# A change to a kernel

A Trainium2 kernel in raw Bass. Each change is traced through the code before it is run; then its result is given, and at the end why.

## The inputs

From the reference program:

~~~python
kernel_name = 'mk_xattn_ffn_d1_seqx_r8_7d802f'
~~~

The reference program's inputs, by name, type and shape:

~~~text
x: float32 [8, 56, 128]
ctx_768: float32 [8, 1500, 96]
L0_xattn_Wq: float32 [128, 512]
L0_xattn_Wk: float32 [96, 512]
L0_xattn_Wv: float32 [96, 512]
L0_xattn_Wout: float32 [512, 128]
L0_xattn_bout: float32 [128]
L0_ffn_clip_x: float32 [1]
L0_ffn_clip_down: float32 [1]
L0_ffn_w_gate: float32 [352, 128]
L0_ffn_w_up: float32 [352, 128]
L0_ffn_w_down: float32 [128, 352]
~~~

## The kernel

This version passes the check below. Parts that the changes do not touch are left out, as marked.

~~~python
import concourse.bass as bass
from concourse import mybir
from contextlib import ExitStack
F32 = mybir.dt.float32
F32R = mybir.dt.float32r
BF16 = mybir.dt.bfloat16
ACT = mybir.ActivationFunctionType
ALU = mybir.AluOpType
AX = mybir.AxisListType
B, S, D = 8, 56, 128
M, C = 1500, 96
H, DH = 8, 64
F = 352
KT = 125
T = M // KT
HQ = H * S
G = 4
GQ = HQ // G
MC = 500
NM = M // MC
CHUNKS = G * NM
PAIRS = B // 2
TOK = 2 * S
ALLTOK = B * S
LAG = 3
NATIVE = (2, 5, 8, 11)
SPLIT = tuple(t for t in range(T) if t not in NATIVE)
# ... lines 28 to 35 stand in the diff
QMAX = 127.0
ROUND = 1.5 * 2.0 ** 23
HALVES = [slice(0, ALLTOK // 2), slice(ALLTOK // 2, ALLTOK)]
FT = [(0, 128), (128, 128), (256, 96)]
def chunks_at(b, t):
# ... lines 41 to 44 left out
    if b == 0:
        return [(1, c) for c in range(sum(FIRST_CHUNK_PLAN[:t]), sum(FIRST_CHUNK_PLAN[:t + 1]))]
# ... lines 47 to 54 stand in the diff
            return stack.enter_context(nc.sbuf_tensor(name, shape, dt))
        def ps(name, cols=512, dt=F32):
            return stack.enter_context(nc.psum_tensor(name, [128, cols], dt))
        def sem(name):
# ... lines 59 to 70 stand in the diff
        stats = sb("stats", [TOK, PAIRS, 6])
        mv = sb("mv", [TOK, PAIRS, 2])
        rstd = sb("rstd", [TOK, PAIRS])
        veps = sb("veps", [TOK, PAIRS])
        nt = sb("nt", [TOK, PAIRS])
        minus_half = sb("minus_half", [TOK, PAIRS])
        xn = sb("xn", [TOK, PAIRS, D])
        xnT = sb("xnT", [D, ALLTOK])
# ... lines 79 to 83 left out
        q_hi = sb("q_hi", [C + 1, B, HQ], F32R)
        q_lo = sb("q_lo", [C, B, HQ], F32R)
        ctxT_in = [sb(f"ctxT_in{p}", [C, M]) for p in range(2)]
        ctxT_hi = [sb(f"ctxT_hi{p}", [C + 1, M], F32R) for p in range(3)]
        ctxT_lo = [sb(f"ctxT_lo{p}", [C, M], F32R) for p in range(2)]
        ctx_in = [sb(f"ctx_in{p}", [KT, NS, C]) for p in range(2)]
        ctx_hi = [sb(f"ctx_hi{p}", [KT, NS, D], F32R) for p in range(2)]
        ctx_lo = [sb(f"ctx_lo{p}", [KT, NS, C], F32R) for p in range(2)]
        ctx_nat = [sb(f"ctx_nat{p}", [KT, NN, D]) for p in range(2)]
        chunk_max = sb("chunk_max", [GQ, G, NM])
        maxima = [sb(f"maxima{p}", [GQ, G]) for p in range(2)]
        e_full = sb("e_full", [KT, RING, HQ])
# ... lines 96 to 100 left out
        attn = sb("attn", [C, H, 2, S])
# ... lines 102 to 124 left out
        ht1, ht2 = sb("ht1", [128, 3, ALLTOK]), sb("ht2", [128, 3, ALLTOK], BF16)
        hq = sb("hq", [128, 3, ALLTOK], BF16)
        x1T, y = sb("x1T", [D, ALLTOK]), sb("y", [D, ALLTOK])
# ... lines 128 to 148 stand in the diff
            xhT_made x1T_made x1T_copied xmax3_step xmax_step xmax_spread xscale_made x_raised x_quantised
            gate_made up_made up2_made silu_made h_made last_h_made h_step hmax_ready hmax_spread hs_made
# ... lines 151 to 156 stand in the diff
        norm_half = [sem(f"norm_half{k}") for k in range(2)]
        max_moved = [sem(f"max_moved{p}") for p in range(2)]
        block = stack.enter_context(nc.Block())
# ... lines 160 to 167 stand in the diff
            if b == 0:
# ... lines 169 to 174 stand in the diff
                sp.dma_start(ctxT_in[b % 2][:, :], ctxT_d[b, :, :]).then_inc(ctxT_loaded[b % 2], 16)
            def load_ctx(b):
                sp.dma_start(ctx_in[b % 2][:, :, :].rearrange("k t c -> k (t c)"), ctx_d[b, :, 0:NS * C])\
                    .then_inc(ctx_loaded[b % 2], 16)
            def load_nat(b):
# ... lines 180 to 197 stand in the diff
            sp.dma_start(wu[0:96, 2, :], wu_d[256:F, :]).then_inc(s.ffn_loaded, 16)
            sp.dma_start(wd[:, :], wd_d).then_inc(s.ffn_loaded, 16)
            wait_ctxT_lo(sp, 0)
            load_ctxT(2)
            sp.wait_ge(s.ctx_lo_made, 2)
# ... lines 203 to 219 left out
        def _(pool):
            pool.memset(ident[:, :], 0.0).then_inc(s.ident_made, 1)
            pool.wait_ge(s.ident_made, 1)
            pool.memset(minus_half[:, :], -0.5).then_inc(s.consts_made, 1)
            pool.wait_ge(s.consts_made, 1)
# ... lines 225 to 256 stand in the diff
                                   q_hi[0:C, 1:B, h * S:(h + 1) * S], ALU.subtract).then_inc(s.q_lo_made, 1)
            for n in range(T * B):
                b, t = divmod(n, T)
                if t in SPLIT:
                    k = n % RING
# ... lines 262 to 267 stand in the diff
                        .then_inc(s.pow2_made, 1)
            pool.wait_ge(s.veps2_made, PAIRS)
            pool.tensor_tensor(rstd2[:, :], veps2[:, :], minus_half[:, 0:1], ALU.pow).then_inc(s.pow2_made, 1)
            pool.wait_ge(s.silu_made, 3)
            pool.wait_ge(s.up2_made, 1)
            for cols in HALVES:
                pool.tensor_tensor(hh[0:96, 2, cols], silu[0:96, 2, cols], up2[:, cols], ALU.mult)\
                    .then_inc(s.last_h_made, 1)
        @block.scalar
# ... lines 277 to 325 stand in the diff
                    .then_inc(s.ctxT_hi_made, 1)
            def split_ctx_hi(b, k):
                if k == 0:
                    act.wait_ge(ctx_loaded[b % 2], 16 * (b // 2 + 1))
                    if b >= 2:
                        act.wait_ge(s.pv_done, T * (b - 1))
                tiles = slice(k * HALF_S, (k + 1) * HALF_S)
                act.activation(ctx_hi[b % 2][:, tiles, 0:C], ctx_in[b % 2][:, tiles, :], ACT.Copy)\
                    .then_inc(s.ctx_hi_made, 1)
# ... lines 335 to 346 stand in the diff
                if t in SPLIT:
                    act.activation(e_hi[:, k, :], p_s[n % 2][0:KT, 0:HQ], ACT.Exp, scale=SCALE)\
# ... lines 349 to 378 left out
            for f, (f0, fn) in enumerate(FT):
                act.wait_ge(s.gate_made, f + 1)
                act.activation(silu[0:fn, f, :], g_banks[f][0:fn, 0:ALLTOK], ACT.Silu,
                               scale=xscale[0:fn, f:f + 1]).then_inc(s.silu_made, 1)
# ... lines 383 to 391 left out
        def _(dve):
            dve.memset(filler[:, :], 0.0).then_inc(s.filler_made, 1)
            dve.memset(warm[:, :], 0.0).then_inc(s.warm_made, 1)
            dve.memset(hmax[:, :], 0.0)
# ... lines 396 to 421 stand in the diff
                    dve.wait_ge(s.scored, T * (b - 1))
                dve.tensor_tensor(ctxT_lo[b % 2][:, key_piece(k)], ctxT_in[b % 2][:, key_piece(k)],
                                  ctxT_hi[b % 3][0:C, key_piece(k)], ALU.subtract).then_inc(s.ctxT_lo_made, 1)
            def split_ctx_lo(b, k):
                if b == 0:
                    dve.wait_ge(s.first_ctx_hi_made, 1)
                else:
                    dve.wait_ge(s.ctx_hi_made, 2 * (b - 1) + k + 1)
                if k == 0 and b >= 2:
                    dve.wait_ge(s.pv_done, T * (b - 1))
                tiles = slice(k * HALF_S, (k + 1) * HALF_S)
                dve.tensor_tensor(ctx_lo[b % 2][:, tiles, :], ctx_in[b % 2][:, tiles, :], ctx_hi[b % 2][:, tiles, 0:C],
                                  ALU.subtract).then_inc(s.ctx_lo_made, 1)
            def chunk(b, c):
                dve.wait_ge(s.max_scored, CHUNKS * b + c + 1)
# ... lines 437 to 458 stand in the diff
                    dve.wait_ge(s.pv_done, T * b + T)
                    dve.transpose(den_t[:, :], p_o[par][C:128, 0:HQ]).then_inc(s.norm_step, 1)
                elif step == 1:
                    dve.wait_ge(s.norm_step, done + 1)
# ... lines 463 to 477 left out
            def normalise_last():
# ... lines 479 to 492 left out
                def rows(k, cols, blocks, heads):
# ... lines 494 to 496 left out
                def scale(k, cols, blocks, heads):
# ... lines 498 to 510 left out
                rows(*halves[1])
                scale(*halves[1])
# ... lines 513 to 518 stand in the diff
                elif step == 1:
                    dve.wait_ge(s.x1_made, p + 1)
                    dve.bn_stats(stats2[:, :], x1_now[:, :]).then_inc(s.ln2_step, 1)
# ... lines 522 to 538 left out
            def quantise_weights():
# ... lines 540 to 559 left out
                for n, (w, q, r, cols) in enumerate(jobs):
                    dve.wait_ge(s.w_step2, 1 + n)
                    dve.tensor_scalar(q, wt2[0:w.shape[0], cols], -QMAX - 1, None, ALU.max)\
# ... lines 563 to 584 stand in the diff
                        split_ctx_lo(b + 1, (t - 5) // 2)
                    if b % 2 == 0 and b and t >= T - 3:
                        for step in ((0,), (1,), (2, 3))[t - (T - 3)]:
# ... lines 588 to 644 left out
            for k, cols in enumerate(HALVES):
                dve.wait_ge(s.last_h_made, k + 1)
                last = largest(2 + k, 2, cols)
# ... lines 648 to 674 left out
            for k, cols in enumerate(HALVES):
                dve.wait_ge(s.y_made, k + 1)
                dve.scalar_tensor_tensor(y[:, cols], y_banks[k][:, 0:ALLTOK // 2], hs[:, 0:1], x1T[:, cols],
                                         ALU.mult, ALU.add).then_inc(s.y_step, 1)
        @block.tensor
        def _(pe):
            def busy(n, bank):
                for _ in range(n):
# ... lines 683 to 709 stand in the diff
                b, t = divmod(n, T)
                if t == 0:
# ... lines 712 to 717 stand in the diff
                o = p_s[n % 2][0:KT, 0:HQ]
                pe.matmul(o, ctxT_lo[b % 2][:, keys], q_hi[0:C, b, :], start=True, stop=False)
                pe.matmul(o, ctxT_hi[b % 3][0:C, keys], q_lo[:, b, :], start=False, stop=False)
                if t == 0:
                    pe.wait_ge(max_moved[b % 2], 16 * G * (b // 2 + 1))
                pe.matmul(o, ctxT_hi[b % 3][:, keys], q_hi[:, b, :], start=False, stop=True).then_inc(s.scored, 1)
            def weighted(n):
# ... lines 725 to 734 stand in the diff
                        pe.wait_ge(nat_loaded[b % 2], 16 * (b // 2 + 1))
# ... lines 736 to 747 left out
                pe.wait_ge(s.lo_made, splits_before(n) + 1)
                pe.matmul(o[:, 0:HQ], ctx_hi[b % 2][:, j, :], e_lo[:, k, :], start=False, stop=(t == T - 1),
                          skip_group_check=True).then_inc(s.pv_done, 1)
# ... lines 751 to 773 stand in the diff
                for f, (f0, fn) in enumerate(FT):
                    if k < 2:
                        last = pe.transpose(o[:, f0:f0 + fn], (wg_q, wu_q)[k][0:fn, f, :], ident16[0:fn, 0:fn])
                    else:
# ... lines 778 to 833 stand in the diff
                weighted(n)
# ... lines 835 to 871 left out
            for f, (f0, fn) in enumerate(FT):
                pe.wait_ge(s.h_quantised, f + 1)
                for k, cols in enumerate(HALVES):
                    last = pe.matmul(y_banks[k][:, 0:ALLTOK // 2], wdT[0:fn, f, :], hq[0:fn, f, cols],
# ... lines 876 to 878 left out
def newton(dve, r, t, v, step, n):
    dve.tensor_tensor(t, r, r, ALU.mult).then_inc(step, 1)
    dve.wait_ge(step, n + 1)
    dve.tensor_tensor(t, t, v, ALU.mult).then_inc(step, 1)
    dve.wait_ge(step, n + 2)
    dve.scalar_tensor_tensor(r, t, 3.0, r, ALU.subtract, ALU.mult).then_inc(step, 1)
    dve.wait_ge(step, n + 3)
def kernel(x, ctx_768, L0_xattn_Wq, L0_xattn_Wk, L0_xattn_Wv, L0_xattn_Wout, L0_xattn_bout,
# ... lines 887 to 892 left out
    arrays = {
# ... lines 894 to 906 stand in the diff
    nc = bacc.Bacc("TRN2", target_bir_lowering=False, num_devices=1)
    args = [nc.dram_tensor(k, v.shape, mybir.dt.from_np(v.dtype), kind="ExternalInput").ap() for k, v in arrays.items()]
    out = nc.dram_tensor("out_d", (D, ALLTOK), F32, kind="ExternalOutput").ap()
# ... lines 910 to 913 left out
~~~

## The check

Each version is built for the chip and then run in the instruction-level simulator with its race detector on. The run must end, and the outputs must be finite and agree with the reference within bounds. A version can fail by a data race, a semaphore race, a deadlock, NaN or inf, wrong values, a read of memory that it has not written, or a refusal by the build. The simulator fills memory that was never written with NaN and refuses most reads of bytes that still belong to an earlier tile.

## Change 1, to the kernel above

~~~diff
--- before.py
+++ after.py
@@ -28,8 +28,8 @@
 NS, NN = len(SPLIT), len(NATIVE)
 HALF_S = NS // 2
 FIRST_CHUNK_PLAN = (0, 1, 1, 1, 1, 1, 1, 2, 2, 2)
-FIRST_QUERY_PLAN = (1, 2, 2, 3)
-DVE_HEADS = 2
+FULL_HEADS = 3
+HP = H // 2
 RING = 4
 SCALE = DH ** -0.5
 EPS = 1e-5
@@ -47,8 +47,7 @@
     return [(b + 1, t + 2)]
 def splits_before(n):
     return NS * (n // T) + sum(t < n % T for t in SPLIT)
-def program(nc, x_d, ctxT_d, ctx_d, wqT_d, wkT_d, wvT_d, wout_d, bout_d, clipx_d, clipd_d,
-            wg_d, wu_d, wd_d, out_d):
+def program(nc, x_d, ctxT_d, ctx_d, wqT_d, wkT_d, wvT_d, wout_d, misc_d, wg_d, wu_d, wd_d, out_d):
     stack = ExitStack()
     with stack:
         def sb(name, shape, dt=F32):
@@ -59,12 +58,11 @@
             return stack.enter_context(nc.semaphore(name))
         ident = sb("ident", [128, 128])
         ident16 = sb("ident16", [128, 128], BF16)
-        wqT, wkT = sb("wqT", [DH, H, D]), sb("wkT", [DH, H, C])
-        wvT, wout = sb("wvT", [DH, H, C]), sb("wout", [DH, H, D])
-        wqk = sb("wqk", [D, H, C])
-        wvo = sb("wvo", [C, H, D])
-        bout = sb("bout", [TOK, D])
-        clips = sb("clips", [128, 2])
+        wqT, wkT = sb("wqT", [2 * DH, HP, D]), sb("wkT", [2 * DH, HP, C])
+        wvT, wout = sb("wvT", [2 * DH, HP, C]), sb("wout", [2 * DH, HP, D])
+        wqk = sb("wqk", [D, 2, HP, C])
+        wvo = sb("wvo", [C, 2, HP, D])
+        misc = sb("misc", [128, D + 2])
         sig127 = sb("sig127", [128, 2])
         x_in = sb("x_in", [TOK, PAIRS, D])
         xb = sb("xb", [TOK, PAIRS, D])
@@ -128,21 +126,26 @@
         warm = sb("warm", [1, 2])
         filler = sb("filler", [128, 1], BF16)
         q_full = [buf[0:C, j, S:ALLTOK] for buf in (silu, hh, ht1) for j in range(3)]
-        p_s = [ps(f"p_s{i}") for i in range(2)]
+        p_sw = ps("p_sw", 2 * 512)
         p_m = ps("p_m", NM * 512)
-        p_o = [ps(f"p_o{i}") for i in range(2)]
-        p_x = ps("p_x")
+        p_n = ps("p_n", NM * 512)
+        p_s = [p_sw[:, 512 * i:512 * i + 512] for i in range(2)]
         p_mb = [p_m[:, 512 * i:512 * i + 512] for i in range(NM)]
-        q_banks = [p_s[0], p_s[1], p_o[0], p_o[1]]
+        p_nb = [p_n[:, 512 * i:512 * i + 512] for i in range(NM)]
+        p_o, p_x = p_nb[0:2], p_nb[2]
+        q_banks = [p_s[0], p_s[1], p_s[0], p_s[1], p_mb[0], p_mb[1], p_x, p_o[1]]
+        qk_banks = [p_s, p_nb[0:2]]
+        first_q = [p_s[0][0:C, 0:GQ], p_s[1][0:C, 0:GQ], p_x[0:C, 0:GQ], p_x[0:C, GQ:2 * GQ]]
+        row_banks = [p_mb[2], p_mb[2], p_mb[2], p_o[0]]
         g_banks = [p_s[0], p_s[1], p_x]
         u_banks = p_mb
         xh_banks = [p_o[0], p_s[1]]
         y_banks = [p_o[0], p_o[1]]
         names = """
-            x_loaded qk_loaded vo_loaded bias_loaded ffn_loaded filler_made warm_made ident_made consts_made ones_made
-            ln_step pow_made xn_made xnT_made xnT_copied wqk_made wqk_copied wvo_made wvo_copied clip_exp clip_step
-            first_q_made first_q_hi_made first_q_full_made first_ctxT_hi_made first_ctxT_lo_made first_ctx_hi_made first_q_lo_made q_made q_hi_made q_full_made q_lo_made
-            last_q_lo_made row_made ctxT_hi_made ctxT_lo_made ctx_hi_made ctx_lo_made
+            x0_loaded x_loaded vo_loaded misc_loaded ffn_loaded filler_made warm_made ident_made consts_made ones_made
+            ln_step ln0_step pow_made xn_made xnT_made xnT_copied wqk_made wqk_copied wvo_made wvo_copied clip_exp clip_step
+            first_q_made first_q_hi_made first_q_full_made ctxT0_hi_made ctxT0_rest_made ctxT1_hi_made first_ctxT_lo_made first_ctx_hi_made
+            first_q_lo_made first_max_made xb_made q_made q_hi_made q_full_made q_lo_made last_q_lo_made row_made ctxT_hi_made ctxT_lo_made ctx_hi_made ctx_lo_made
             max_scored chunk_max_made max_made scored exp_made lo_made pv_done norm_step attn_made last_attn_made
             projected x1_made x1_kept ln2_step veps2_made pow2_made x_centred xh_made
             w_step w_step2 w_quantised wT_made wT_copied
@@ -151,6 +154,8 @@
             h_step2 h_raised h_quantised y_made y_step out_stored""".split()
         sems = {n: sem(n) for n in names}
         s = type("Sems", (), sems)
+        qk_loaded = [sem(f"qk_loaded{k}") for k in range(2)]
+        first_ctxT_loaded = [sem(f"first_ctxT_loaded{k}") for k in range(NM)]
         ctxT_loaded = [sem(f"ctxT_loaded{p}") for p in range(2)]
         ctx_loaded = [sem(f"ctx_loaded{p}") for p in range(2)]
         nat_loaded = [sem(f"nat_loaded{p}") for p in range(2)]
@@ -160,8 +165,12 @@
         def key_piece(k):
             return slice(k * MC, (k + 1) * MC)
         def wait_ctxT_hi(eng, b, k):
-            if b < 2:
-                eng.wait_ge(s.first_ctxT_hi_made, b + 1)
+            if b == 0 and k == 0:
+                eng.wait_ge(s.ctxT0_hi_made, 1)
+            elif b == 0:
+                eng.wait_ge(s.ctxT0_rest_made, k)
+            elif b == 1:
+                eng.wait_ge(s.ctxT1_hi_made, k + 1)
             else:
                 eng.wait_ge(s.ctxT_hi_made, NM * (b - 2) + k + 1)
         def wait_ctxT_lo(eng, b):
@@ -169,6 +178,11 @@
                 eng.wait_ge(s.first_ctxT_lo_made, 1)
             else:
                 eng.wait_ge(s.ctxT_lo_made, NM * b)
+        def wait_ctxT_in(eng, b):
+            if b % 2:
+                eng.wait_ge(ctxT_loaded[1], 16 * (b // 2 + 1))
+            else:
+                eng.wait_ge(ctxT_loaded[0], 16 * (b // 2))
         @block.sync
         def _(sp):
             def load_ctxT(b):
@@ -180,18 +194,22 @@
                 sp.dma_start(ctx_nat[b % 2][:, :, 0:C],
                              ctx_d[b, :, NS * C:T * C].rearrange("k (t c) -> k t c", c=C)).then_inc(nat_loaded[b % 2], 16)
             def move_max(b, g):
-                sp.wait_ge(s.max_made, G * b + g + 1)
+                sp.wait_ge(s.max_made, G * (b - 1) + g + 1)
                 sp.dma_start(q_hi[C:C + 1, b, g * GQ:(g + 1) * GQ].bitcast(F32),
                              maxima[b % 2][:, g:g + 1]).then_inc(max_moved[b % 2], 16)
-            sp.dma_start(x_in[:, :, :], x_d).then_inc(s.x_loaded, 16)
-            sp.dma_start(wqT[:, :, :], wqT_d).then_inc(s.qk_loaded, 16)
-            load_ctxT(0)
-            sp.wait_ge(s.qk_loaded, 32)
-            load_ctxT(1)
+            sp.dma_start(x_in[:, 0, :], x_d[:, 0, :]).then_inc(s.x0_loaded, 16)
+            sp.dma_start(wqT[:, 0:2, :], wqT_d[:, 0:2, :]).then_inc(qk_loaded[0], 16)
+            sp.dma_start(x_in[:, 1:PAIRS, :], x_d[:, 1:PAIRS, :]).then_inc(s.x_loaded, 16)
+            for k in range(NM):
+                sp.dma_start(ctxT_in[0][:, key_piece(k)], ctxT_d[0, :, key_piece(k)]).then_inc(first_ctxT_loaded[k], 16)
             load_ctx(0)
             load_nat(0)
+            load_ctxT(1)
             load_ctx(1)
             load_nat(1)
+            sp.dma_start(wvT[:, :, :], wvT_d).then_inc(s.vo_loaded, 16)
+            sp.dma_start(wout[:, :, :], wout_d).then_inc(s.vo_loaded, 16)
+            sp.dma_start(misc[:, :], misc_d).then_inc(s.misc_loaded, 16)
             sp.dma_start(wg[:, 0:2, :], wg_d[0:256, :].rearrange("(t p) h -> p t h", p=128)).then_inc(s.ffn_loaded, 16)
             sp.dma_start(wg[0:96, 2, :], wg_d[256:F, :]).then_inc(s.ffn_loaded, 16)
             sp.dma_start(wu[:, 0:2, :], wu_d[0:256, :].rearrange("(t p) h -> p t h", p=128)).then_inc(s.ffn_loaded, 16)
@@ -225,32 +243,35 @@
             pool.affine_select(out=ident[:, :], in_=ident[:, :], compare_op=ALU.not_equal, fill=1.0,
                                base=0, pattern=[[-1, 128]], channel_multiplier=1).then_inc(s.ident_made, 1)
             pool.wait_ge(s.ident_made, 2)
-            pool.tensor_copy(ident16[:, :], ident[:, :]).then_inc(s.ident_made, 1)
-            pool.wait_ge(s.ident_made, 3)
             pool.memset(ctxT_hi[0][C:C + 1, :].bitcast(F32), -1.0).then_inc(s.ones_made, 1)
             pool.wait_ge(s.ones_made, 1)
+            pool.wait_ge(s.ln0_step, 3)
+            pool.tensor_tensor(rstd[:, 0:1], veps[:, 0:1], minus_half[:, 0:1], ALU.pow).then_inc(s.pow_made, 1)
+            pool.wait_ge(s.pow_made, 1)
             pool.memset(ctx_hi[0][:, :, C:D].bitcast(F32), 1.0).then_inc(s.ones_made, 1)
             pool.wait_ge(s.ones_made, 2)
+            pool.wait_ge(s.ln_step, 3)
+            pool.tensor_tensor(rstd[:, 1:PAIRS], veps[:, 1:PAIRS], minus_half[:, 1:PAIRS], ALU.pow)\
+                .then_inc(s.pow_made, 1)
+            pool.wait_ge(s.pow_made, 2)
             pool.memset(ctx_nat[0][:, :, C:D], 1.0).then_inc(s.ones_made, 1)
             pool.wait_ge(s.ones_made, 3)
-            pool.wait_ge(s.ln_step, 3)
-            pool.tensor_tensor(rstd[:, :], veps[:, :], minus_half[:, :], ALU.pow).then_inc(s.pow_made, 1)
-            pool.wait_ge(s.pow_made, 1)
+            for k in range(1, NM):
+                pool.wait_ge(first_ctxT_loaded[k], 16)
+                pool.tensor_copy(ctxT_hi[0][0:C, key_piece(k)], ctxT_in[0][:, key_piece(k)]).then_inc(s.ctxT0_rest_made, 1)
+                pool.wait_ge(s.ctxT0_rest_made, k)
+            pool.wait_ge(s.ctxT0_hi_made, 1)
+            pool.tensor_tensor(ctxT_lo[0][:, :], ctxT_in[0][:, :], ctxT_hi[0][0:C, :], ALU.subtract)\
+                .then_inc(s.first_ctxT_lo_made, 1)
+            pool.wait_ge(s.first_q_full_made, 3)
+            pool.tensor_tensor(q_lo[:, 0, :], e_full[0:C, 0, :], q_hi[0:C, 0, :], ALU.subtract)\
+                .then_inc(s.first_q_lo_made, 1)
+            pool.wait_ge(ctx_loaded[0], 16)
+            pool.tensor_copy(ctx_hi[0][:, :, 0:C], ctx_in[0][:, :, :]).then_inc(s.first_ctx_hi_made, 1)
+            pool.wait_ge(s.first_ctx_hi_made, 1)
             pool.memset(ctxT_hi[1][C:C + 1, :].bitcast(F32), -1.0).then_inc(s.ones_made, 1)
             pool.wait_ge(s.ones_made, 4)
-            pool.memset(ctx_hi[1][:, :, C:D].bitcast(F32), 1.0).then_inc(s.ones_made, 1)
-            pool.wait_ge(s.ones_made, 5)
-            pool.memset(ctx_nat[1][:, :, C:D], 1.0).then_inc(s.ones_made, 1)
-            pool.wait_ge(s.ones_made, 6)
-            pool.memset(ctxT_hi[2][C:C + 1, :].bitcast(F32), -1.0).then_inc(s.ones_made, 1)
-            pool.wait_ge(s.ones_made, 7)
-            wait_ctxT_hi(pool, 0, 0)
-            pool.tensor_tensor(ctxT_lo[0][:, :], ctxT_in[0][:, :], ctxT_hi[0][0:C, :], ALU.subtract)\
-                .then_inc(s.first_ctxT_lo_made, 1)
-            pool.wait_ge(s.first_q_full_made, G)
-            pool.tensor_tensor(q_lo[:, 0, :], e_full[0:C, 0, :], q_hi[0:C, 0, :], ALU.subtract)\
-                .then_inc(s.first_q_lo_made, 1)
-            for h in range(H - DVE_HEADS):
+            for h in range(FULL_HEADS):
                 pool.wait_ge(s.q_full_made, h + 1)
                 pool.tensor_tensor(q_lo[:, 1:B, h * S:(h + 1) * S],
                                    q_full[h].rearrange("p (b i) -> p b i", i=S),
@@ -262,6 +283,25 @@
                     pool.wait_ge(s.exp_made, 2 * n + 2)
                     pool.tensor_tensor(e_lo[:, k, :], e_full[:, k, :], e_hi[:, k, :], ALU.subtract)\
                         .then_inc(s.lo_made, 1)
+                if n == 4:
+                    pool.wait_ge(s.lo_made, splits_before(n + 1))
+                    pool.memset(ctx_hi[1][:, :, C:D].bitcast(F32), 1.0).then_inc(s.ones_made, 1)
+                    pool.wait_ge(s.ones_made, 5)
+                    pool.memset(ctx_nat[1][:, :, C:D], 1.0).then_inc(s.ones_made, 1)
+                    pool.wait_ge(s.ones_made, 6)
+                if n == 7:
+                    pool.wait_ge(s.lo_made, splits_before(n + 1))
+                    pool.memset(ctxT_hi[2][C:C + 1, :].bitcast(F32), -1.0).then_inc(s.ones_made, 1)
+                    pool.wait_ge(s.ones_made, 7)
+                if n == T + 2:
+                    pool.wait_ge(s.misc_loaded, 16)
+                    pool.tensor_tensor(xb[:, :, :], x_in[:, :, :],
+                                       misc[0:TOK, 0:D].unsqueeze(1).to_broadcast([TOK, PAIRS, D]), ALU.add)\
+                        .then_inc(s.xb_made, 1)
+                    pool.wait_ge(s.xb_made, 1)
+                if n == T + 5:
+                    pool.tensor_copy(ident16[:, :], ident[:, :]).then_inc(s.ident_made, 1)
+                    pool.wait_ge(s.ident_made, 3)
                 if b % 2 and b >= 3 and t == 1:
                     pool.wait_ge(s.veps2_made, (b - 1) // 2)
                     pool.tensor_tensor(rstd2[:, :], veps2[:, :], minus_half[:, 0:1], ALU.pow)\
@@ -277,49 +317,49 @@
         def _(act):
             act.wait_ge(s.warm_made, 1)
             act.activation(warm[:, :], warm[:, :], ACT.Exp)
-            act.dma_start(wkT[:, :, :], wkT_d).then_inc(s.qk_loaded, 16)
-            act.dma_start(clips[:, 0:1], clipx_d).then_inc(s.bias_loaded, 16)
-            act.dma_start(clips[:, 1:2], clipd_d).then_inc(s.bias_loaded, 16)
-            act.dma_start(bout[:, :], bout_d).then_inc(s.bias_loaded, 16)
-            act.dma_start(wvT[:, :, :], wvT_d).then_inc(s.vo_loaded, 16)
-            act.dma_start(wout[:, :, :], wout_d).then_inc(s.vo_loaded, 16)
+            act.dma_start(wkT[:, 0:2, :], wkT_d[:, 0:2, :]).then_inc(qk_loaded[0], 16)
+            act.dma_start(wkT[:, 2:HP, :], wkT_d[:, 2:HP, :]).then_inc(qk_loaded[1], 16)
+            act.dma_start(wqT[:, 2:HP, :], wqT_d[:, 2:HP, :]).then_inc(qk_loaded[1], 16)
             for k in range(2):
                 act.wait_ge(s.wqk_made, k + 1)
-                act.activation(wqk[:, 4 * k:4 * k + 4, :],
-                               p_mb[k][:, 0:4 * C].rearrange("p (h c) -> p h c", c=C), ACT.Copy)\
+                act.activation(wqk[:, :, 2 * k:2 * k + 2, :].rearrange("d k j c -> d k (j c)"),
+                               (p_sw, p_n)[k][:, 0:1024].rearrange("d (k c) -> d k c", k=2)[:, :, 0:2 * C], ACT.Copy)\
                     .then_inc(s.wqk_copied, 1)
                 if k == 0:
                     act.wait_ge(s.xnT_made, 1)
                     act.activation(xnT[:, 0:TOK], p_mb[2][:, 0:TOK], ACT.Copy, scale=-0.5).then_inc(s.xnT_copied, 1)
-            for g in range(G):
+            for g in range(2):
                 act.wait_ge(s.first_q_made, g + 1)
-                act.activation(q_hi[0:C, 0, g * GQ:(g + 1) * GQ], q_banks[g][0:C, 0:GQ], ACT.Copy)\
-                    .then_inc(s.first_q_hi_made, 1)
+                act.activation(q_hi[0:C, 0, g * GQ:(g + 1) * GQ], first_q[g], ACT.Copy).then_inc(s.first_q_hi_made, 1)
+            act.wait_ge(s.first_q_made, G)
+            act.activation(q_hi[0:C, 0, 2 * GQ:HQ], p_x[0:C, 0:2 * GQ], ACT.Copy).then_inc(s.first_q_hi_made, 2)
+            act.activation(e_full[0:C, 0, 2 * GQ:HQ], p_x[0:C, 0:2 * GQ], ACT.Copy).then_inc(s.first_q_full_made, 1)
+            for g in range(2):
+                act.activation(e_full[0:C, 0, g * GQ:(g + 1) * GQ], first_q[g], ACT.Copy)\
+                    .then_inc(s.first_q_full_made, 1)
             act.wait_ge(s.xnT_made, 2)
-            act.activation(xnT[:, TOK:ALLTOK], p_x[:, TOK:ALLTOK], ACT.Copy, scale=-0.5).then_inc(s.xnT_copied, 1)
-            for g in range(G):
-                act.activation(e_full[0:C, 0, g * GQ:(g + 1) * GQ], q_banks[g][0:C, 0:GQ], ACT.Copy)\
-                    .then_inc(s.first_q_full_made, 1)
-            act.wait_ge(s.bias_loaded, 48)
-            act.activation(sig127[:, :], clips[:, :], ACT.Exp, scale=-1.0).then_inc(s.clip_exp, 1)
+            act.activation(xnT[:, TOK:ALLTOK], p_s[1][:, 0:ALLTOK - TOK], ACT.Copy, scale=-0.5).then_inc(s.xnT_copied, 1)
             def row_copy(k, cols):
                 act.wait_ge(s.row_made, k + 1)
-                act.activation(q_hi[C:C + 1, 0, cols], p_x[C:C + 1, cols], ACT.Copy)\
+                act.activation(q_hi[C:C + 1, 0, cols], row_banks[3 * k][C:C + 1, cols], ACT.Copy)\
                     .then_inc(max_moved[0], 8 * G)
-            for h in range(H):
-                q_psum = q_banks[h % 4][0:C, S:ALLTOK]
-                if h == H - DVE_HEADS - 1:
-                    row_copy(0, slice(0, 3 * GQ))
-                if h == H - DVE_HEADS:
-                    row_copy(1, slice(3 * GQ, HQ))
+            def split_q(h):
+                q_psum = q_banks[h][0:C, S:ALLTOK]
                 act.wait_ge(s.q_made, h + 1)
                 act.activation(q_hi[0:C, 1:B, h * S:(h + 1) * S], q_psum.rearrange("p (b i) -> p b i", i=S), ACT.Copy)\
                     .then_inc(s.q_hi_made, 1)
-                if h < H - DVE_HEADS:
+                if h < FULL_HEADS:
                     act.activation(q_full[h], q_psum, ACT.Copy).then_inc(s.q_full_made, 1)
+            for h in range(3):
+                split_q(h)
+            row_copy(0, slice(0, 3 * GQ))
+            split_q(3)
+            row_copy(1, slice(3 * GQ, HQ))
+            split_q(4)
+            split_q(5)
             def split_ctxT_hi(b, k):
                 if k == 0:
-                    act.wait_ge(ctxT_loaded[b % 2], 16 * (b // 2 + 1))
+                    wait_ctxT_in(act, b)
                     if b >= 3:
                         act.wait_ge(s.scored, T * (b - 2))
                 act.activation(ctxT_hi[b % 3][0:C, key_piece(k)], ctxT_in[b % 2][:, key_piece(k)], ACT.Copy)\
@@ -335,12 +375,16 @@
             for n in range(T * B):
                 b, t = divmod(n, T)
                 k = n % RING
-                if b == 0 and t in (2, 6):
-                    part = t // 4
-                    act.wait_ge(s.wvo_made, part + 1)
-                    act.activation(wvo[:, 4 * part:4 * part + 4, :],
-                                   p_x[0:C, 0:4 * D].rearrange("p (h c) -> p h c", c=D), ACT.Copy)\
-                        .then_inc(s.wvo_copied, 1)
+                if b == 0 and t in (1, 2):
+                    split_q(5 + t)
+                if b == 1 and t == T - 1:
+                    act.wait_ge(s.wvo_made, 1)
+                    for k, bank in enumerate((p_o[0], p_x)):
+                        act.activation(wvo[:, k, :, :], bank[0:C, 0:HP * D].rearrange("p (j c) -> p j c", c=D), ACT.Copy)\
+                            .then_inc(s.wvo_copied, 1)
+                if b == 1 and t == 2:
+                    act.wait_ge(s.misc_loaded, 16)
+                    act.activation(sig127[:, :], misc[:, D:D + 2], ACT.Exp, scale=-1.0).then_inc(s.clip_exp, 1)
                 act.wait_ge(s.scored, n + 1)
                 if n >= RING:
                     act.wait_ge(s.pv_done, n - RING + 1)
@@ -396,26 +440,55 @@
             dve.memset(rounding[:, 0:1], ROUND)
             dve.memset(rounding[:, 1:2], QMAX + 1 - ROUND)
             dve.memset(wmax[:, :], 1.0).then_inc(s.w_step, 1)
+            dve.wait_ge(s.x0_loaded, 16)
+            dve.bn_stats(stats[:, 0, :], x_in[:, 0, :]).then_inc(s.ln0_step, 1)
+            dve.wait_ge(s.ln0_step, 1)
+            dve.bn_aggr(mv[:, 0, :], stats[:, 0, :]).then_inc(s.ln0_step, 1)
+            dve.wait_ge(s.ln0_step, 2)
+            dve.tensor_scalar(veps[:, 0:1], mv[:, 0, 1:2], EPS, None, ALU.add).then_inc(s.ln0_step, 1)
             dve.wait_ge(s.x_loaded, 16)
-            for p in range(PAIRS):
+            for p in range(1, PAIRS):
                 last = dve.bn_stats(stats[:, p, :], x_in[:, p, :])
             last.then_inc(s.ln_step, 1)
+            dve.wait_ge(s.ln0_step, 3)
+            dve.wait_ge(s.pow_made, 1)
+            dve.scalar_tensor_tensor(nt[:, 0:1], rstd[:, 0:1], rstd[:, 0:1], veps[:, 0:1], ALU.mult, ALU.mult)\
+                .then_inc(s.ln0_step, 1)
+            dve.wait_ge(s.ln0_step, 4)
+            dve.scalar_tensor_tensor(rstd[:, 0:1], nt[:, 0:1], 3.0, rstd[:, 0:1], ALU.subtract, ALU.mult)\
+                .then_inc(s.ln0_step, 1)
+            dve.wait_ge(s.ln0_step, 5)
+            def centre(p):
+                dve.tensor_scalar(xn[:, p, :], x_in[:, p, :], mv[:, p, 0:1], rstd[:, p:p + 1],
+                                  ALU.subtract, ALU.mult).then_inc(s.xn_made, 1)
+            centre(0)
             dve.wait_ge(s.ln_step, 1)
-            for p in range(PAIRS):
+            for p in range(1, PAIRS):
                 last = dve.bn_aggr(mv[:, p, :], stats[:, p, :])
             last.then_inc(s.ln_step, 1)
             dve.wait_ge(s.ln_step, 2)
-            dve.tensor_scalar(veps[:, :], mv[:, :, 1], EPS, None, ALU.add).then_inc(s.ln_step, 1)
+            dve.tensor_scalar(veps[:, 1:PAIRS], mv[:, 1:PAIRS, 1], EPS, None, ALU.add).then_inc(s.ln_step, 1)
+            dve.wait_ge(first_ctxT_loaded[0], 16)
+            dve.tensor_copy(ctxT_hi[0][0:C, key_piece(0)], ctxT_in[0][:, key_piece(0)]).then_inc(s.ctxT0_hi_made, 1)
             dve.wait_ge(s.ln_step, 3)
-            dve.wait_ge(s.pow_made, 1)
-            newton(dve, rstd[:, :], nt[:, :], veps[:, :], s.ln_step, 3)
-            for p in range(PAIRS):
-                dve.tensor_scalar(xn[:, p, :], x_in[:, p, :], mv[:, p, 0:1], rstd[:, p:p + 1],
-                                  ALU.subtract, ALU.mult).then_inc(s.xn_made, 1)
-            def first_ctxT_hi(b):
-                dve.wait_ge(ctxT_loaded[b], 16)
-                dve.tensor_copy(ctxT_hi[b][0:C, :], ctxT_in[b][:, :]).then_inc(s.first_ctxT_hi_made, 1)
-            first_ctxT_hi(0)
+            dve.wait_ge(s.pow_made, 2)
+            newton(dve, rstd[:, 1:PAIRS], nt[:, 1:PAIRS], veps[:, 1:PAIRS], s.ln_step, 3)
+            for p in range(1, PAIRS):
+                centre(p)
+            def ctxT1_hi(k):
+                if k == 0:
+                    dve.wait_ge(ctxT_loaded[1], 16)
+                dve.tensor_copy(ctxT_hi[1][0:C, key_piece(k)], ctxT_in[1][:, key_piece(k)]).then_inc(s.ctxT1_hi_made, 1)
+            def first_max(g):
+                dve.wait_ge(s.max_scored, NM * (g + 1))
+                banks = (p_m, p_n)[g % 2][0:GQ, :].rearrange("p (k c) -> p k c", k=NM)
+                dve.reduce_max(maxima[0][:, g:g + 1], banks[:, :, 0:MC], AX.XY).then_inc(s.first_max_made, 1)
+            def split_q_lo(h):
+                dve.wait_ge(s.q_hi_made, h + 1)
+                heads_q = slice(h * S, (h + 1) * S)
+                dve.tensor_tensor(q_lo[:, 1:B, heads_q],
+                                  q_banks[h][0:C, S:ALLTOK].rearrange("p (b i) -> p b i", i=S),
+                                  q_hi[0:C, 1:B, heads_q], ALU.subtract).then_inc(s.last_q_lo_made, 1)
             def split_ctxT_lo(b, k):
                 wait_ctxT_hi(dve, b, k)
                 if k == 0 and b >= 2:
@@ -437,22 +510,10 @@
                 dve.reduce_max(chunk_max[:, c // NM, c % NM:c % NM + 1], p_mb[c % NM][0:GQ, 0:MC], AX.X)\
                     .then_inc(s.chunk_max_made, 1)
             def group(b, g):
-                dve.wait_ge(s.chunk_max_made, CHUNKS * b + NM * g + NM)
+                dve.wait_ge(s.chunk_max_made, CHUNKS * (b - 1) + NM * g + NM)
                 dve.reduce_max(maxima[b % 2][:, g:g + 1], chunk_max[:, g, :], AX.X).then_inc(s.max_made, 1)
-            for c in range(CHUNKS):
-                chunk(0, c)
-                if c >= NM and c % NM == 0:
-                    group(0, c // NM - 1)
-            group(0, G - 1)
-            first_ctxT_hi(1)
-            dve.wait_ge(ctx_loaded[0], 16)
-            dve.tensor_copy(ctx_hi[0][:, :, 0:C], ctx_in[0][:, :, :]).then_inc(s.first_ctx_hi_made, 1)
-            for h in range(H - DVE_HEADS, H):
-                dve.wait_ge(s.q_hi_made, h + 1)
-                heads_q = slice(h * S, (h + 1) * S)
-                dve.tensor_tensor(q_lo[:, 1:B, heads_q],
-                                  q_banks[h % 4][0:C, S:ALLTOK].rearrange("p (b i) -> p b i", i=S),
-                                  q_hi[0:C, 1:B, heads_q], ALU.subtract).then_inc(s.last_q_lo_made, 1)
+            for g in range(G):
+                first_max(g)
             def normalise(b, par, step):
                 done = 5 * b
                 if step == 0:
@@ -513,6 +574,8 @@
             def residual(p, step, last=False):
                 if step == 0:
                     dve.wait_ge(s.projected, p + 1)
+                    if p == 0:
+                        dve.wait_ge(s.xb_made, 1)
                     dve.tensor_tensor(x1_now[:, :], p_x[0:TOK, 0:D],
                                       xb[:, p, :], ALU.add)\
                         .then_inc(s.x1_made, 1)
@@ -563,22 +626,32 @@
                         .then_inc(s.w_quantised, 1)
             for b in range(B):
                 if b == 0:
+                    split_q_lo(3)
+                    split_q_lo(4)
+                    split_q_lo(5)
+                    ctxT1_hi(0)
                     split_ctx_lo(0, 0)
-                    split_ctx_lo(0, 1)
-                    dve.wait_ge(s.bias_loaded, 48)
-                    dve.tensor_tensor(xb[:, :, :], x_in[:, :, :],
-                                      bout[:, :].unsqueeze(1).to_broadcast([TOK, PAIRS, D]), ALU.add)
-                    dve.wait_ge(s.clip_exp, 1)
-                    dve.tensor_scalar(sig127[:, :], sig127[:, :], 1.0, QMAX, ALU.add, ALU.mult)\
-                        .then_inc(s.clip_step, 1)
-                    dve.wait_ge(s.clip_step, 1)
-                    dve.reciprocal(sig127[:, :], sig127[:, :])
                 for t in range(T):
                     at = chunks_at(b, t)
                     for nb, c in at:
                         chunk(nb, c)
-                    if t <= 2 and b + 1 < B:
+                    if b == 0 and t in (1, 2):
+                        ctxT1_hi(t)
+                    if b == 0 and t in (3, 4):
+                        split_q_lo(t + 3)
+                    if b == 0 and t == 2:
+                        split_ctx_lo(0, 1)
+                    if b == 0 and t in (6, 8, 9):
+                        split_ctxT_lo(1, (6, 8, 9).index(t))
+                    if t <= 2 and 0 < b < B - 1:
                         split_ctxT_lo(b + 1, t)
+                    if b == 1 and t == 8:
+                        dve.wait_ge(s.clip_exp, 1)
+                        dve.tensor_scalar(sig127[:, :], sig127[:, :], 1.0, QMAX, ALU.add, ALU.mult)\
+                            .then_inc(s.clip_step, 1)
+                    if b == 1 and t == 9:
+                        dve.wait_ge(s.clip_step, 1)
+                        dve.reciprocal(sig127[:, :], sig127[:, :])
                     if 3 <= t <= 7 and b:
                         normalise(b - 1, (b - 1) % 2, t - 3)
                     if t in (5, 7) and b + 1 < B:
@@ -683,27 +756,44 @@
                     pe.matmul(bank[:, :], filler[:, :].to_broadcast([128, 128]),
                               filler[:, :].to_broadcast([128, 512]), start=True, stop=True)
             pe.wait_ge(s.filler_made, 1)
-            busy(11, p_x)
-            pe.wait_ge(s.qk_loaded, 32)
-            for h in range(H):
-                last = pe.matmul(p_mb[h // 4][:, (h % 4) * C:(h % 4 + 1) * C], wqT[:, h, :], wkT[:, h, :],
-                                 start=True, stop=True)
-                if h % 4 == 3:
+            busy(8, p_x)
+            for j in range(HP):
+                if j % 2 == 0:
+                    pe.wait_ge(qk_loaded[j // 2], 32)
+                for k in range(2):
+                    rows = slice(k * DH, (k + 1) * DH)
+                    last = pe.matmul(qk_banks[j // 2][k][:, (j % 2) * C:(j % 2 + 1) * C], wqT[rows, j, :], wkT[rows, j, :],
+                                     start=True, stop=True)
+                if j % 2:
                     last.then_inc(s.wqk_made, 1)
-                if h == 3:
-                    pe.wait_ge(s.ident_made, 2)
-                    pe.wait_ge(s.xn_made, 1)
-                    pe.transpose(p_mb[2][:, 0:TOK], xn[:, 0, :], ident[0:TOK, 0:TOK]).then_inc(s.xnT_made, 1)
-            def max_chunk(b, c, first=False):
+            pe.wait_ge(s.ident_made, 2)
+            pe.wait_ge(s.xn_made, 1)
+            pe.transpose(p_mb[2][:, 0:TOK], xn[:, 0, :], ident[0:TOK, 0:TOK]).then_inc(s.xnT_made, 1)
+            busy(2, p_x)
+            def first_max_chunks(g):
+                pe.wait_ge(s.first_q_hi_made, g + 1)
+                if g >= 2:
+                    pe.wait_ge(s.first_max_made, g - 1)
+                for k in range(NM):
+                    if g == 1 and k == 0:
+                        pe.wait_ge(s.wqk_copied, 2)
+                    if g == 1 and k == 2:
+                        pe.wait_ge(s.first_q_full_made, 1)
+                    if g == 0:
+                        wait_ctxT_hi(pe, 0, k)
+                    pe.matmul((p_mb, p_nb)[g % 2][k][0:GQ, 0:MC], q_hi[0:C, 0, g * GQ:(g + 1) * GQ],
+                              ctxT_hi[0][0:C, key_piece(k)], start=True, stop=True).then_inc(s.max_scored, 1)
+            def max_chunk(b, c):
                 g, k = c // NM, c % NM
                 if g == 0:
                     wait_ctxT_hi(pe, b, k)
-                if first:
-                    pe.wait_ge(s.first_q_hi_made, g + 1)
-                elif b == 1:
-                    pe.wait_ge(s.q_hi_made, H)
-                if CHUNKS * b + c >= NM:
-                    pe.wait_ge(s.chunk_max_made, CHUNKS * b + c - NM + 1)
+                if b == 1 and k == 0:
+                    pe.wait_ge(s.q_hi_made, 2 * g + 2)
+                if b == 1 and c < 2:
+                    pe.wait_ge(s.last_q_lo_made, c + 2)
+                done = CHUNKS * (b - 1) + c - NM + 1
+                if done > 0:
+                    pe.wait_ge(s.chunk_max_made, done)
                 pe.matmul(p_mb[k][0:GQ, 0:MC], q_hi[0:C, b, g * GQ:(g + 1) * GQ],
                           ctxT_hi[b % 3][0:C, key_piece(k)], start=True, stop=True).then_inc(s.max_scored, 1)
             def scores(n):
@@ -712,6 +802,9 @@
                     wait_ctxT_lo(pe, b)
                     if b == 0:
                         pe.wait_ge(s.first_q_lo_made, 1)
+                        pe.wait_ge(s.q_full_made, FULL_HEADS)
+                if n == 1:
+                    pe.wait_ge(s.last_q_lo_made, 1)
                 if n >= 2:
                     pe.wait_ge(s.exp_made, 2 * (n - 1))
                 keys = slice(t * KT, (t + 1) * KT)
@@ -725,10 +818,12 @@
                 b, t = divmod(n, T)
                 k, o = n % RING, p_o[b % 2]
                 if t == 0:
-                    if b < 2:
-                        pe.wait_ge(s.last_q_lo_made, DVE_HEADS)
-                    else:
+                    if b == 1:
+                        pe.wait_ge(s.last_q_lo_made, H - FULL_HEADS)
+                    elif b >= 2:
                         pe.wait_ge(s.attn_made, b - 1)
+                    if b == 2:
+                        pe.wait_ge(s.wvo_copied, 2)
                 if t in NATIVE:
                     j = NATIVE.index(t)
                     if j == 0:
@@ -751,23 +846,23 @@
             def project(p):
                 pe.wait_ge(s.attn_made, 2 * p + 2)
                 for h in range(H):
-                    last = pe.matmul(p_x[0:TOK, 0:D], attn[:, h, :, :].rearrange("c b i -> c (b i)"), wvo[:, h, :],
+                    last = pe.matmul(p_x[0:TOK, 0:D], attn[:, h, :, :].rearrange("c b i -> c (b i)"), wvo[:, h % 2, h // 2, :],
                                      start=(h == 0), stop=(h == H - 1))
                 last.then_inc(s.projected, 1)
             def project_last(p):
                 for h in range(H):
                     pe.wait_ge(s.last_attn_made, 1 + h // 4)
-                    last = pe.matmul(p_x[0:TOK, 0:D], attn[:, h, :, :].rearrange("c b i -> c (b i)"), wvo[:, h, :],
+                    last = pe.matmul(p_x[0:TOK, 0:D], attn[:, h, :, :].rearrange("c b i -> c (b i)"), wvo[:, h % 2, h // 2, :],
                                      start=(h == 0), stop=(h == H - 1))
                 last.then_inc(s.projected, 1)
-            def weights_vo(k):
-                if k == 0:
-                    pe.wait_ge(s.vo_loaded, 32)
-                else:
-                    pe.wait_ge(s.wvo_copied, k)
-                for j in range(4):
-                    last = pe.matmul(p_x[0:C, j * D:(j + 1) * D], wvT[:, 4 * k + j, :], wout[:, 4 * k + j, :],
-                                     start=True, stop=True)
+            def weights_vo():
+                pe.wait_ge(s.vo_loaded, 32)
+                pe.wait_ge(s.attn_made, 1)
+                for j in range(HP):
+                    for k, bank in enumerate((p_o[0], p_x)):
+                        rows = slice(k * DH, (k + 1) * DH)
+                        last = pe.matmul(bank[0:C, j * D:(j + 1) * D], wvT[rows, j, :], wout[rows, j, :],
+                                         start=True, stop=True)
                 last.then_inc(s.wvo_made, 1)
             def transpose_weights(k):
                 o = p_mb[k].bitcast(BF16)
@@ -778,56 +873,65 @@
                         last = pe.transpose(o[0:fn, f * D:(f + 1) * D], wd_q[:, f0:f0 + fn], ident16[:, :])
                 last.then_inc(s.wT_made, 1)
             def query(h):
-                if h < 4:
-                    pe.wait_ge(s.first_q_full_made, h + 1)
+                if h < 2:
+                    pe.wait_ge(s.first_q_full_made, 3)
+                    pe.wait_ge(s.xnT_copied, 2)
+                elif h < 4:
+                    pe.wait_ge(s.q_full_made, h - 1)
+                elif h < 6:
+                    pe.wait_ge(s.first_max_made, G - 1)
                 else:
-                    pe.wait_ge(s.q_full_made, h - 3)
-                pe.matmul(q_banks[h % 4][0:C, S:ALLTOK], wqk[:, h, :], xnT[:, S:ALLTOK], start=True, stop=True)\
+                    pe.wait_ge(s.first_max_made, G)
+                pe.matmul(q_banks[h][0:C, S:ALLTOK], wqk[:, h % 2, h // 2, :], xnT[:, S:ALLTOK], start=True, stop=True)\
                     .then_inc(s.q_made, 1)
             def row(g):
-                return pe.matmul(p_x[C:C + 1, g * GQ:(g + 1) * GQ], maxima[0][:, g:g + 1], ident[0:GQ, 0:GQ],
+                return pe.matmul(row_banks[g][C:C + 1, g * GQ:(g + 1) * GQ], maxima[0][:, g:g + 1], ident[0:GQ, 0:GQ],
                                  start=True, stop=True)
-            busy(1, p_x)
             pe.wait_ge(s.xnT_copied, 1)
-            for h in range(H):
-                if h % 4 == 0:
-                    pe.wait_ge(s.wqk_copied, h // 4 + 1)
-                last = pe.matmul(q_banks[h // 2][0:C, (h % 2) * S:(h % 2 + 1) * S], wqk[:, h, :],
-                                 xnT[:, 0:S], start=True, stop=True)
-                if h % 2:
-                    last.then_inc(s.first_q_made, 1)
+            for g in range(G):
+                if g % 2 == 0:
+                    pe.wait_ge(s.wqk_copied, g // 2 + 1)
+                for k in range(2):
+                    last = pe.matmul(first_q[g][:, k * S:(k + 1) * S], wqk[:, k, g, :], xnT[:, 0:S], start=True, stop=True)
+                last.then_inc(s.first_q_made, 1)
+            first_max_chunks(0)
+            first_max_chunks(1)
+            pe.wait_ge(s.first_q_full_made, 3)
             for p in range(1, PAIRS):
                 pe.wait_ge(s.xn_made, p + 1)
-                last = pe.transpose(p_x[:, p * TOK:(p + 1) * TOK], xn[:, p, :], ident[0:TOK, 0:TOK])
+                last = pe.transpose(p_s[1][:, (p - 1) * TOK:p * TOK], xn[:, p, :], ident[0:TOK, 0:TOK])
             last.then_inc(s.xnT_made, 1)
-            heads = iter(range(H))
-            for g, n_heads in enumerate(FIRST_QUERY_PLAN):
-                for k in range(NM):
-                    max_chunk(0, NM * g + k, first=True)
-                if g == 0:
-                    pe.wait_ge(s.xnT_copied, 2)
-                for k in range(n_heads):
-                    if g == G - 1 and k == 1:
-                        pe.wait_ge(s.max_made, G - 1)
-                        for i in range(G - 1):
-                            last = row(i)
-                        last.then_inc(s.row_made, 1)
-                    query(next(heads))
-            pe.wait_ge(s.ones_made, 7)
-            pe.wait_ge(max_moved[0], 8 * G)
-            pe.wait_ge(s.max_made, G)
+            query(0)
+            first_max_chunks(2)
+            query(1)
+            first_max_chunks(3)
+            query(2)
+            query(3)
+            query(4)
+            for g in range(G - 1):
+                last = row(g)
+            last.then_inc(s.row_made, 1)
+            query(5)
+            pe.wait_ge(s.ones_made, 3)
+            pe.wait_ge(s.first_max_made, G)
             row(G - 1).then_inc(s.row_made, 1)
             for n in range(T * B):
                 b, t = divmod(n, T)
                 if n == T:
-                    pe.wait_ge(s.q_lo_made, H - DVE_HEADS)
+                    pe.wait_ge(s.q_lo_made, FULL_HEADS)
+                    pe.wait_ge(s.last_q_lo_made, H - FULL_HEADS)
+                    pe.wait_ge(s.ones_made, 6)
+                if n == 2 * T:
+                    pe.wait_ge(s.ones_made, 7)
                 scores(n)
                 for nb, c in chunks_at(b, t):
                     max_chunk(nb, c)
                 if b % 2 == 0 and b and t == 8:
                     project((b - 2) // 2)
-                if b == 0 and t in (1, 5):
-                    weights_vo(t // 4)
+                if b == 0 and t in (1, 2):
+                    query(5 + t)
+                if b == 1 and t == T - 2:
+                    weights_vo()
                 if n >= LAG:
                     weighted(n - LAG)
             for n in range(T * B - LAG, T * B):
@@ -894,13 +998,13 @@
         "x_in_d": a["x"].reshape(PAIRS, TOK, D).transpose(1, 0, 2),
         "ctxT_d": ctx.transpose(0, 2, 1),
         "ctx_d": ctx.reshape(B, T, KT, C)[:, SPLIT + NATIVE].transpose(0, 2, 1, 3).reshape(B, KT, T * C),
-        "wqT_d": a["L0_xattn_Wq"].reshape(D, H, DH).transpose(2, 1, 0),
-        "wkT_d": a["L0_xattn_Wk"].reshape(C, H, DH).transpose(2, 1, 0),
-        "wvT_d": a["L0_xattn_Wv"].reshape(C, H, DH).transpose(2, 1, 0),
-        "wout_d": a["L0_xattn_Wout"].reshape(H, DH, D).transpose(1, 0, 2),
-        "bout_d": np.broadcast_to(a["L0_xattn_bout"][None], (TOK, D)),
-        "clipx_d": np.broadcast_to(a["L0_ffn_clip_x"][None], (128, 1)),
-        "clipd_d": np.broadcast_to(a["L0_ffn_clip_down"][None], (128, 1)),
+        "wqT_d": a["L0_xattn_Wq"].reshape(D, HP, 2, DH).transpose(2, 3, 1, 0).reshape(2 * DH, HP, D),
+        "wkT_d": a["L0_xattn_Wk"].reshape(C, HP, 2, DH).transpose(2, 3, 1, 0).reshape(2 * DH, HP, C),
+        "wvT_d": a["L0_xattn_Wv"].reshape(C, HP, 2, DH).transpose(2, 3, 1, 0).reshape(2 * DH, HP, C),
+        "wout_d": a["L0_xattn_Wout"].reshape(HP, 2, DH, D).transpose(1, 2, 0, 3).reshape(2 * DH, HP, D),
+        "misc_d": np.concatenate([np.broadcast_to(a["L0_xattn_bout"][None], (128, D)),
+                                  np.broadcast_to(a["L0_ffn_clip_x"][None], (128, 1)),
+                                  np.broadcast_to(a["L0_ffn_clip_down"][None], (128, 1))], axis=1),
         "wg_d": a["L0_ffn_w_gate"], "wu_d": a["L0_ffn_w_up"], "wd_d": a["L0_ffn_w_down"],
     }
     arrays = {k: np.ascontiguousarray(v) for k, v in arrays.items()}
~~~

### Trace

1. Hunks in order.
   - Constants: `FIRST_QUERY_PLAN` and `DVE_HEADS` go; `FULL_HEADS = 3` and `HP = 4` come.
   - Weights: 128-row layouts for `wqT`, `wkT`, `wvT`, `wout`; `wqk` and `wvo` are indexed `[.., h % 2, h // 2, ..]`; `misc` replaces `bout` and `clips`.
   - PSUM: `p_sw` (2 banks), `p_m` (3), `p_n` (3), with aliases `p_s`, `p_o`, `p_x`, `q_banks`, `first_q`, `row_banks`.
   - Semaphores: the first `ctxT`, `ctx` and layernorm steps get new ones; `max_made` and `chunk_max_made` now start at b = 1.
   - SP: loads are reordered and cut into pieces.
   - Pool: new prologue; `n == 4, 7, T+2, T+5` blocks inside the loop.
   - ACT: new prologue, `split_q`, and blocks in the main loop for `split_q`, `wvo` and `sig127`.
   - DVE: pair-0 layernorm first, `first_max`, `split_q_lo`, `ctxT1_hi`.
   - PE: row-paired weight products, `first_max_chunks`, new query order, `weights_vo` at b = 1, t = 10.
   - Host: layouts to match.

2. Space and layout. PSUM is 2+3+3 = 8 banks, exactly the memory. `wqT` and its three fellows halve per partition, so SBUF shrinks. Host rows are `k*DH + dh` and the middle index is j, with head 2j+k; `wqk[:, h % 2, h // 2, :]` reads the same head. This closes.

3. Row tiles. K = 64 products at rows 0:64 and 64:128 sit in different row tiles, and the Trainium skill's PSUM page says that different row tiles may not write one bank together. `qk_banks[j // 2][k]` sends k = 0 and k = 1 to different banks (`p_s[0]`/`p_s[1]`, then `p_nb[0]`/`p_nb[1]`). `weights_vo` uses `p_o[0]` and `p_x`. Closed.

4. First queries. `first_q[0]` overwrites `p_s[0]` after `wqk_copied` 1. g = 2, 3 go to `p_x`, which ACT reads only after `first_q_made` 4. `first_q_hi_made` goes 1, 2, 4; PE waits for 1, 2, 3, 4 and each is met. In `first_max_chunks(1)`, k = 0 waits `wqk_copied` 2 (frees `p_nb[0:2]`) and k = 2 waits `first_q_full_made` 1, whose copy is ACT's last read of `p_x`. Closed.

5. Later first chunks. g = 2 reuses `p_m` after `first_max_made` 1; g = 3 reuses `p_n` after 2. The transposes into `p_s[1]` (3*112 = 336 columns) follow `first_q_full_made` 3. query(1) needs `xnT_copied` 2; query(2) and query(3) need `q_full_made` 1 and 2; query(4) and query(5) on `p_mb[0]`, `p_mb[1]` need `first_max_made` 3. Rows 0 to 2 land in `p_mb[2]` after that same wait; row 3 lands in `p_o[0]` after `first_max_made` 4. `row_banks[3 * k]` reads banks 2 and `p_o[0]`, as written. Closed.

6. Could the prologue lock? ACT waits in the order q0, q1, q2, row 1, q3, row 2, q4, q5. PE issues q0 to q4, the rows, q5, then row 3 after `ones_made` 3. PE asks ACT only for `q_full_made` 2 meanwhile. Pool reaches `ones_made` 3 after `ln0_step` 3 and `ln_step` 3, which DVE gives before needing Pool's second power. No cycle.

7. Entry to the main loop. `max_moved[0]` gets 32 + 32 = 64 = 16*G from the row copies, and `scores(0)` waits for 64, so `p_mb[2]` and `p_o[0]` are free. `max_chunk(1, 0)` waits `last_q_lo_made` 2 (heads 3, 4 done), c = 1 waits 3 (head 5). The `done` count for c = 2 is 0, for c = 3 it is 1. DVE's `chunk(1, 0)` waits `max_scored` 13, after 12 from the first maxima. `ctxT1_hi(1)` at t = 1 precedes PE's c = 1 at t = 2; `ctxT1_hi(2)` likewise precedes c = 2. `query(6)` and `query(7)` at t = 1, 2 meet ACT's `split_q(6)` and `split_q(7)`; `weighted(12)` waits `last_q_lo_made` 5 before writing `p_o[1]`. Closed.

8. Loads. For b = 2, `wait_ctxT_in` asks `ctxT_loaded[0]` for 16, since b = 0 now uses other semaphores; b = 3 asks `ctxT_loaded[1]` for 32. `load_ctxT(2)` waits `first_ctxT_lo_made`, behind Pool's own reads and `ctxT0_hi_made`. Closed.

9. `weights_vo` on PE at n = 22: it waits `vo_loaded` 32 and `attn_made` 1, which frees `p_o[0]`. DVE's normalise(0) runs at b = 1, t = 3 to 7 and needs `pv_done` 12, given by `weighted(11)` at n = 14. The next writer of `p_o[0]`, `weighted(24)`, waits `wvo_copied` 2. Banks close.

10. ACT's side of the same product, by hand. The loop body begins `k = n % RING`. At b = 1, t = 11, n = 23, so k = 3. Then `for k, bank in enumerate((p_o[0], p_x)):` rebinds the same Python name, and after it k = 1. The removed block used `part`, which left k alone. Does anything after it use k? The printed `act.activation(e_hi[:, k, :], ...)` does, but only `if t in SPLIT`, and t = 11 is in `NATIVE`. The native branch is among the omitted lines 349 to 378. `e_full` has RING slots, Pool reads `e_full[:, k, :]` with k = n % RING, and a native tile has no other printed store, so its exponentials should go to `e_full[:, k, :]`, now slot 1 in place of slot 3.

11. What touches slot 1 then? n = 21 (t = 9, in `SPLIT`) used slot 21 % 4 = 1. Pool does `e_lo[:, k, :] = e_full[:, k, :] - e_hi[:, k, :]` for it after `exp_made` 44. ACT at n = 23 has waited for `scored` 24, `pv_done` 20 and `wvo_made` 1. Do these order Pool's read first? `pv_done` 20 is `weighted(19)`, which waited only for the `lo_made` of n = 19. `scores(23)` waits `exp_made` 44, ACT's own count. `weighted(21)`, which would wait for Pool's n = 21, is issued by PE at n = 24, after `scores(24)`. No printed wait puts Pool's read of slot 1 before ACT's write. With the intended slot 3 (n = 19), `pv_done` 20 would have covered it.

12. Consequence for values: `weighted(23)` takes k = 23 % 4 = 3 and would find the exponentials of n = 19 for the last key tile of batch 1. Those are finite but wrong, for numerator and denominator alike. This comes later than the access of step 11.

13. Remaining places. Pool's added blocks do not rebind k after use. `xb` waits `misc_loaded`, and `residual` waits `xb_made`. `sig127` is written by ACT, then DVE waits `clip_exp`, then `clip_step`. Layernorm pair 0 computes nt = r*r*v and (nt - 3)*r, as `newton` does, with the -0.5 in the `xnT` copies. All close.

14. Weighing. Synchronisation and banks in the rewritten prologue hold. The fault is the rebound `k` at n = 23: an unordered ACT write of `e_full` slot 1 against Pool's read for n = 21, with wrong values in batch 1 behind it. The race is met first if the detector judges by ordering; wrong values are the fallback. The one reservation is that the native store's index is among the omitted lines. The forecast is a data race.

Verdict before the run: it fails with a data race (chance of passing: 12 in 100).

### Result

The version failed with a data race.

~~~text
RaceCondition: Single-core race (core 0)
WRITE(e_full) without proper synchronization with prior op READ(e_full) which is Pool instruction #42, but this WRITE is only synchronized with Pool instructions through #41.
Prior Instruction I-251 :  PL TensorTensor wait:S[exp_made]>=44 out=[dt.float32r@e_lo_set+448:[[1792, 125], [1, 448]]] in=[dt.float32@e_full_set+448:[[1792, 125], [1, 448]], dt.float32r@e_hi_set+448:[[1792, 125], [1, 448]]] op=AluOpType.subtract  update:S[lo_made]++1
Current Instruction I-512 : ACT Activation out=[dt.float32@e_full_set+448:[[1792, 125], [1, 448]]] in=[dt.float32@p_sw_set+512:[[1024, 125], [1, 448]], 0, 0.125, 0] func=ActivationFunctionType.Exp  update:S[exp_made]+=2
~~~

## Trying a fix

Step 10 found this fault. The message's `e_full_set+448` is slot 1, since `HQ` is 448; `p_sw_set+512` is `p_s[1]`, fitting n = 23; and Pool's wait for `exp_made` 44 is that of n = 21. The two `wvo` copies need their own loop name.

~~~diff
--- before.py
+++ after.py
@@ -380,6 +380,6 @@
                 if b == 1 and t == T - 1:
                     act.wait_ge(s.wvo_made, 1)
-                    for k, bank in enumerate((p_o[0], p_x)):
-                        act.activation(wvo[:, k, :, :], bank[0:C, 0:HP * D].rearrange("p (j c) -> p j c", c=D), ACT.Copy)\
+                    for part, bank in enumerate((p_o[0], p_x)):
+                        act.activation(wvo[:, part, :, :], bank[0:C, 0:HP * D].rearrange("p (j c) -> p j c", c=D), ACT.Copy)\
                             .then_inc(s.wvo_copied, 1)
                 if b == 1 and t == 2:
~~~

With `part` as the loop name, `k` stays 3 at n = 23, so the write goes to slot 3. Its last user is n = 19, which `pv_done` 20 covers. The patch adds no wait and moves no byte, and no other printed loop rebinds a ring index in use. The remaining risk is a second fault later in the run that the race hid, in `wvo`, `sig127` or `xb`; their printed waits hold, so a pass is likely. Chance of passing: 88 in 100.

The patched version passed the check.

The run confirms that the race is gone and that nothing hidden behind it fails the check; it was not run on a chip. The rename cures the fault and gives up no overlap and no part of the change. "moves no byte" is false of the exponentials of n = 23, whose write moves from slot 1 to slot 3. The printed lines show no other place to mend.

## Why change 1 failed

A Python `for` makes no scope of its own: its target rebinds the name in the function that holds the loop. The code shows it where `k` is read again after the `enumerate` loop. Before the change the block had no loop and used `part`, so `k` kept the ring slot whose last use the `pv_done` wait covers.

The race could harm a chip too: the Trainium skill's architecture overview says that engines run in parallel and are ordered only by semaphores.

The trace in hindsight. The forecast was right. Steps 10 and 11 decided it, by following `k` past the `enumerate` loop and testing ACT's waits against Pool's read.

Step 6 is false in "PE asks ACT only for `q_full_made` 2 meanwhile". `query(0)` also waits for `first_q_full_made` 3 and `xnT_copied` 2, and `first_max_chunks(2)` and `first_max_chunks(3)` wait for `first_q_hi_made` 3 and 4. ACT gives all of these before `split_q(0)`, so the absence of a cycle stands.

Step 1 is false in giving the first `ctx` step a new semaphore: `first_ctx_hi_made` stands in the names on both sides of the diff, and `ctx_loaded` is unchanged. Nothing later rests on it.

Steps 10 to 12, and the fix with them, rested on the left-out native branch. The message settles that it stores to `e_full` with the rebound index. Step 12's wrong values were not seen in any run, since the race stopped the failing one; in the patched version `k` stays 3, so their cause is gone.

To carry over. When code is added to a function, check whether a loop variable or an assignment in it rebinds a name, here the ring slot `k`, that later lines read before it is set again.
